# A change to a kernel

A Trainium2 kernel in raw Bass. Each change is traced through the code before it is run; then its result is given, and at the end why.

## The inputs

From the reference program:

~~~python
kernel_name = 'mk_xattn_ffn_d1_seqx_r4_2b3bef'
~~~

The reference program's inputs, by name, type and shape:

~~~text
x: float32 [8, 512, 512]
ctx_2048: float32 [8, 1601, 512]
L0_xattn_wq: float32 [512, 512]
L0_xattn_bq: float32 [512]
L0_xattn_wkv: float32 [1024, 512]
L0_xattn_bkv: float32 [1024]
L0_xattn_wp: float32 [512, 512]
L0_xattn_bp: float32 [512]
L0_ffn_w_gate: float32 [512, 8]
L0_ffn_wi_0: float32 [8, 512, 256]
L0_ffn_wi_1: float32 [8, 512, 256]
L0_ffn_wo: float32 [8, 256, 512]
~~~

## The kernel

This version passes the check below. Parts that the changes do not touch are left out, as marked.

~~~python
import itertools
from contextlib import ExitStack, contextmanager
import concourse.bass as bass
from concourse import mybir
F32 = mybir.dt.float32
F16 = mybir.dt.float16
BF16 = mybir.dt.bfloat16
I32 = mybir.dt.int32
U32 = mybir.dt.uint32
ALU = mybir.AluOpType
ACT = mybir.ActivationFunctionType
AX = mybir.AxisListType
P = 128
B, N, C = 8, 512, 512
M = 1601
H, DH = 16, 32
E, TOPK, FF = 8, 2, 256
CC = C // P
QT = N // P
HB = P // DH
NBLK = H // HB
# ... lines 22 to 82 left out
GROUPS = -(-KT // GROUP)
SLOTS = HB * GROUPS
UNITS = B * NBLK
LAST = UNITS * SLOTS
LAG = 3
NP = 4
KEY_CUTS = [0, 512, 896, 1280, M]
RANGE_TILES = [range(KEY_CUTS[r] // P, -(-KEY_CUTS[r + 1] // P)) for r in range(4)]
STACK_CUTS = [0, KEY_CUTS[3], M]
LATE_GROUP = KEY_CUTS[3] // (GROUP * P)
JOB_ORDER = [("k", 0), ("k", 1), ("v", 0), ("k", 2), ("v", 1), ("k", 3), ("v", 2), ("v", 3)]
FIRST_ORDER = [("k", 0), ("k", 1), ("k", 2), ("v", 0), ("v", 1), ("k", 3), ("v", 2), ("v", 3)]
FIRST_JOBS = [28, 31, 34, 37, 39, 43, 45, 47]
FIRST_QUERIES = [29, 36, 38, 40]
FIRST_CONTEXT = [10, 16, 26, 40]
NRAW = 4
BANKS = 3
SUM_LOW, SUM_HIGH = 0.5, float(2 ** 20)
OUT_HIGH = 1e30
TT = B * N // P
TILES = (B * N * TOPK + E * (P - 1)) // P
assert B * N * TOPK % P == 0
def group_tiles(g):
    return range(GROUP * g, min(GROUP * g + GROUP, KT))
def rows_of(kt):
    return P if kt < KT - 1 else TAIL
def steps_of(job):
    kind, _, r = job
    width = KEY_CUTS[r + 1] - KEY_CUTS[r] if kind == "k" else P
    return [width] * (TERMS * CC * (1 if kind == "k" else len(RANGE_TILES[r])))
OUT_SLOTS = dict(load=-6, bias=-2, round=0, ints=3, flip=4, project=10, stats=24)
OUT_SLOTS_END = dict(load=0, bias=4, round=0, ints=1, turn=2, stats=8)
NORM_SLOTS = dict(centre=0, high=1, low=2, xn_flip=4, xn_store=6, gate=12)
NORM_SLOTS_END = dict(centre=0, high=1, low=2, xn_turn=3, xn_store=3)
QUANT_SLOTS = dict(q_round=0, q_ints=3, q_flip=4)
QUANT_SLOTS_FIRST = dict(q_round=0, q_ints=1, q_turn=2)
FOLLOWS = {
    "gate": dict(logits=1), "project": dict(y=1, x2=2, x2_store=8), "q_project": dict(q_u=1, q_high=4, q_low=5, q_store=8),
    "wp_turn": dict(wp_copy=1), "wp_row": dict(wp_spread=1),
}
FOLLOWS_END = {
    "gate": dict(logits=1), "project": dict(y=1, x2=2, x2_store=3), "turn": dict(turned=1, project=2),
    "xn_turn": dict(xn_copy=1, gate=2), "q_turn": dict(q_turned=1), "q_project": dict(q_u=1, q_high=2, q_low=3, q_store=5),
    "wp_turn": dict(wp_copy=1), "wp_row": dict(wp_spread=1),
}
FIRST, END = -64, LAST + 48
class Plan:
    def __init__(self):
        self.table = {}
        for b in range(B):
            main = b > 0
            at = NBLK * (b - 1) * SLOTS if main else FIRST
            self.put("q_load", b, 0, at)
            self.put("q_aggregate", b, 0, at + (14 if main else 9))
            self.put("q_norm", b, 0, at + (15 if main else 9))
            self.put("q_scales", b, 0, at + (34 if main else 20))
            if main:
                self.put("sx_store", b, 0, at + 36)
                self.put("sx_load", b, 0, at + 43)
            for m in range(QT):
                self.put("q_stats", b, m, at + (6 + 2 * m if main else 6))
                self.put("q_centre", b, m, at + (24 + 2 * m if main else 13))
                self.put("q_amax", b, m, at + (27 + 2 * m if main else 18))
# ... lines 146 to 152 stand in the diff
            self.put("aggregate", b, 0, at + (88 if main else 29))
            self.put("norm", b, 0, at + (88 if main else 29))
            for m in range(QT):
                self.put("amax", b, m, at + (18 + 2 * m if main else 6 + m))
                for name, d in (OUT_SLOTS if main else OUT_SLOTS_END).items():
                    self.put(name, b, m, at + d + (28 + 12 * m if main else 11 + 3 * m))
                for name, d in (NORM_SLOTS if main else NORM_SLOTS_END).items():
# ... lines 160 to 166 stand in the diff
        self.end = {}
        for u in range(UNITS):
            new = [(kind, u, r) for kind, r in (JOB_ORDER if u else FIRST_ORDER)]
            if u == 0:
                for job in new:
                    at = FIRST + FIRST_JOBS[new.index(job)]
                    slices.setdefault(at, []).extend((job, m) for m in range(len(steps_of(job))))
                    self.end[job] = at
                continue
            at = (u - 1) * SLOTS
            load = [len(group_tiles(s % GROUPS)) for s in range(SLOTS)]
            total = sum(sum(steps_of(job)) for job in new)
            slot_end = [sum(load[:s + 1]) * total / sum(load) for s in range(SLOTS)]
            spent = 0
            for job in new:
                for m, step in enumerate(steps_of(job)):
                    spent += step
                    s = at + min(sum(e < spent - 0.5 for e in slot_end), SLOTS - 1)
                    slices.setdefault(s, []).append((job, m))
                self.end[job] = s
        for job, s in self.end.items():
            self.put(job[0] + "_ends", job[1], job[2], s + 1)
            if job[0] == "k" and job[2] >= 2:
                self.put("stack", job[1], job[2] - 2, s + 3)
        for v in range(UNITS):
            self.put("normalise", v, 0, (v + 1) * SLOTS + (16 if v % NBLK == 2 else 5))
            self.put("queries", v, 0, (v - 1) * SLOTS + 16 if v else FIRST + 35)
        for name, x in (("small", 5), ("wq_scale", 11), ("wq_ints", 19), ("wq_turn", 20), ("wq_copy", 27), ("sx_turn", 21),
                        ("sx_copy", 26), ("kv_high_k", 17), ("kv_low_k", 25), ("kv_high_v", 30), ("kv_low_v", 33),
                        ("wp_scale", 48), ("wp_ints", 50), ("wp_row", 50)):
            self.put(name, 0, 0, FIRST + x)
        for half in range(2):
            self.put("wp_turn", 0, half, FIRST + 52 + half)
        self.work, self.bank, self.turn, self.finish = {}, {}, {}, {}
        free_from, count = [FIRST] * BANKS, [0] * BANKS
        waiting, alone_until = [], FIRST
        def start(job, until):
            n = min(range(BANKS), key=lambda n: free_from[n])
            self.bank[job], self.turn[job] = n, count[n]
            count[n] += 1
            free_from[n] = until
        for s in range(FIRST, END):
            inside = 0 <= s < LAST
            for job, m in slices.get(s, []):
                if m == 0:
                    assert min(free_from) <= s, (job, s)
                    start(job, self.end[job] + (3 if inside else 2))
                self.work.setdefault(s, []).append((job, m))
                if m == len(steps_of(job)) - 1:
                    self.finish[job] = len(self.finish) + 1
            for kind in FOLLOWS_END:
                waiting += [(kind, b, m) for b, m in self.at(kind, s)]
            while waiting and min(free_from) <= s and (not inside or alone_until <= s):
                job = waiting.pop(0)
                start(job, s + (4 if inside else 2))
                alone_until = s + 4
                self.finish[job] = len(self.finish) + 1
                self.work.setdefault(s, []).append((job, None))
                for name, d in (FOLLOWS if inside else FOLLOWS_END)[job[0]].items():
                    self.put(name, job[1], job[2], s + d)
        assert not waiting
    def put(self, name, b, m, s):
        assert FIRST <= s < END, (name, b, m, s)
        self.table.setdefault((name, s), []).append((b, m))
    def at(self, name, s):
        return self.table.get((name, s), [])
def attention_pass(nc, k, t):
    plan = Plan()
    with phase(nc) as (block, sem):
# ... lines 236 to 262 left out
        o_flipped, xn_flipped, xq_flipped = sem("a_o_flipped"), [sem(f"a_xn_flipped{n}") for n in range(2)], sem("a_xq_flipped")
# ... lines 264 to 304 left out
            if u == 0 and h == 0:
                eng.wait_ge(first_keys, 16 * by_pool)
        def context_low(eng, b, n):
            r, c = n // CC, n % CC
            a, e = KEY_CUTS[r], KEY_CUTS[r + 1]
            p = b * 4 * CC + n
            eng.wait_ge(ctx_high, p + 1)
            eng.tensor_tensor(t["ctx"][:, 1, c, a:e], t["ctx_raw"][p % NRAW][:, 0:e - a], t["ctx"][:, 0, c, a:e],
                              ALU.subtract).then_inc(ctx_split if p >= CC else first_split, 1)
        @block.sync
        def _(sp):
            def load_queries(v):
                sp.wait_ge(q_out[v % 2], 32 * (v // 2 + 1))
                if v >= 2:
                    sp.wait_ge(scores, SLOTS * (v - 1))
                b, kb = v // NBLK, v % NBLK
                for s in range(TERMS):
                    sp.dma_start(t["q_stack"][v % 2][s * DH:(s + 1) * DH, :, :],
                                 t["q_t"][1 if s == 2 else 0, kb, :, b * N:(b + 1) * N]
                                 .rearrange("(j d) n -> d j n", d=DH)).then_inc(queries_in[v % 2], 16)
            for s in range(FIRST, END):
                for b, _ in plan.at("q_load", s):
                    if b >= 1:
                        for n in range(2):
                            sp.wait_ge(q_out[n], 32 * (NBLK // 2) * b)
                    sp.dma_start(t["xm"][:, :, :],
                                 t["x"][b * N:(b + 1) * N, :].rearrange("(t p) c -> p t c", p=P)).then_inc(q_in, 16)
                    if b == 0:
                        sp.dma_start(wq_raw[:, :, :], t["wq"].rearrange("(t p) c -> p t c", p=P)).then_inc(wq_in, 16)
                        for part in range(2):
                            for c in range(CC):
                                sp.dma_start(kv_raw[c][:, part * C:(part + 1) * C],
                                             t["wkv_t"][c * P:(c + 1) * P, part * C:(part + 1) * C]).then_inc(kv_in, 16)
                for u, h in plan.at("stack", s):
                    stack_keys(sp, u, h, range(HB) if u or h else range(HB // 2), keys_in[h][u % 2])
                for v, _ in plan.at("queries", s):
                    load_queries(v)
                for b, n in plan.at("context_load", s):
                    if b or n >= CC:
                        load_context(sp, b, n, ctx_in)
                    if b == 0 and n == 2 * CC - 1:
                        sp.dma_start(wp_raw[:, :, :], t["wp"].rearrange("(t p) c -> p t c", p=P)).then_inc(wp_in, 16)
                for b, _ in plan.at("sx_store", s):
                    sp.wait_ge(q_scaled, 2 * b + 1)
                    with nc.allow_non_contiguous_dma(reason="one scale for each token"):
                        sp.dma_start(t["sx"][b * N:(b + 1) * N].rearrange("(t p) -> p t", p=P),
                                     t["q_scale"][:, :]).then_inc(sx_out, 16)
                for b, _ in plan.at("sx_load", s):
                    sp.wait_ge(sx_out, 16 * b)
                    wait_freed(sp, ("q_project", b - 1, NBLK - 1))
                    sp.dma_start(t["sx_row"][:, :],
                                 t["sx"][b * N:(b + 1) * N][None, :].to_broadcast([P, N])).then_inc(sx_in, 16)
                for b, kb in plan.at("q_store", s):
                    i = b * NBLK + kb
                    sp.wait_ge(q_low, i + 1)
                    sp.dma_start(t["q_t"][:, kb, :, b * N:(b + 1) * N].rearrange("s p n -> p s n"),
                                 t["q_parts"][i % 2][:, :, :]).then_inc(q_out[i % 2], 16)
                    sp.dma_start(t["q_full"][kb, :, b * N:(b + 1) * N], t["xm"][:, kb, :]).then_inc(q_out[i % 2], 16)
                for b, m in plan.at("q_flip", s):
                    i = b * QT + m
# ... lines 365 to 373 stand in the diff
                    if i >= 1:
                        wait_freed(sp, ("project", (i - 1) // QT, (i - 1) % QT))
                    sp.dma_start_transpose(t["oq_t"][:, :, :], t["oq"][:, :]).then_inc(o_flipped, 16)
                for b, m in plan.at("xn_flip", s):
                    i = b * QT + m
# ... lines 379 to 388 stand in the diff
                        sp.wait_ge(x2_ready, i - 1)
                    else:
                        wait_freed(sp, ("wp_row", 0, 0))
                    sp.dma_start(t["x_in"][i % 2][:, :], token_rows(t["x"], b, m)).then_inc(x_in[i % 2], 16)
                for b, m in plan.at("x2_store", s):
                    sp.wait_ge(x2_ready, b * QT + m + 1)
                    sp.dma_start(token_rows(t["x2"], b, m), t["o_full"][b % 2][:, m, :]).then_inc(x2_out[m], 16)
                for b, m in plan.at("xn_store", s):
                    i = b * QT + m
                    sp.wait_ge(xn_low, i + 1)
                    sp.dma_start(token_rows(t["xn"], b, m),
                                 t["xn_parts"][i % 2][:, :, :].rearrange("p s c -> p (s c)").bitcast(F32)).then_inc(xn_out[i % 2], 16)
            for n in range(2):
                sp.wait_ge(xn_out[n], 16 * B * QT // 2)
        @block.tensor
        def _(pe):
            def do_scores(s):
                v, j, g = s // SLOTS, s % SLOTS // GROUPS, s % GROUPS
                if s >= 2:
                    pe.wait_ge(shifted, s - 1)
                if s % SLOTS == 0:
                    wait_keys(pe, v, 0)
                    pe.wait_ge(queries_in[v % 2], 16 * TERMS * (v // 2 + 1))
                if s % SLOTS == LATE_GROUP:
                    wait_keys(pe, v, 1)
                for n, kt in enumerate(group_tiles(g)):
                    r = rows_of(kt)
                    mm = pe.matmul(t["ps_s"][s % 2][0:r, n * N:(n + 1) * N],
                                   t["k_stack"][v % 2][0:TERMS * DH, j, kt * P:kt * P + r],
                                   t["q_stack"][v % 2][0:TERMS * DH, j, :], start=True, stop=True)
                mm.then_inc(scores, 1)
            def begin(job):
                if plan.turn[job] >= 1:
                    pe.wait_ge(freed(job), plan.turn[job])
            def project_keys(job, m):
                _, u, r = job
                c, term = m // TERMS, m % TERMS
                w_part, x_part = (0, 0, 1)[term], (0, 1, 0)[term]
                c0, a, e = u % NBLK * P, KEY_CUTS[r], KEY_CUTS[r + 1]
                if m == 0:
                    begin(job)
                    if u == 0 and r == 0:
                        pe.wait_ge(kv_low, CC)
                    wait_split(pe, CC * (4 * (u // NBLK) + r + 1))
                mm = pe.matmul(bank(job)[:, 0:e - a], t["wkv"][:, w_part, c, c0:c0 + P], t["ctx"][:, x_part, c, a:e],
                               start=(m == 0), stop=(m == TERMS * CC - 1))
                if m == TERMS * CC - 1:
                    mm.then_inc(projected, 1)
            def project_values(job, m):
                _, u, r = job
                n, m = m // (TERMS * CC), m % (TERMS * CC)
                kt = RANGE_TILES[r][n]
                c0 = C + u % NBLK * P
                c, term = m // TERMS, m % TERMS
                w_part, x_part = (0, 0, 1)[term], (0, 1, 0)[term]
                if n == 0 and m == 0:
                    begin(job)
                    if u == 0 and r == 0:
                        pe.wait_ge(kv_low, 2 * CC)
                    if u == 0 and r == 3:
                        pe.wait_ge(padded, 1)
                mm = pe.matmul(bank(job)[:, n * P:(n + 1) * P], t["ctx"][:, x_part, c, kt * P:(kt + 1) * P],
                               t["wkv"][:, w_part, c, c0:c0 + P], start=(m == 0), stop=(m == TERMS * CC - 1))
                if n == len(RANGE_TILES[r]) - 1 and m == TERMS * CC - 1:
                    mm.then_inc(projected, 1)
            def turn_outputs(job):
                _, b, m = job
                begin(job)
                pe.wait_ge(o_ints, b * QT + m + 1)
                ps = bank(job)[:, :].bitcast(BF16)
                for c in range(CC):
                    mm = pe.transpose(ps[:, c * P:(c + 1) * P], t["oq"][:, c * P:(c + 1) * P], k["idb"][:, :])
                mm.then_inc(projected, 1)
            def project_outputs(job):
                _, b, m = job
                begin(job)
                if b + 1 < B:
                    pe.wait_ge(o_flipped, 16 * (b * QT + m + 1))
                else:
                    wait_freed(pe, ("turn", b, m))
                for c in range(CC):
                    mm = pe.matmul(bank(job)[:, :], t["oq_t"][:, c, :], t["wp_t"][:, c, :], start=(c == 0),
                                   stop=(c == CC - 1))
                mm.then_inc(projected, 1)
            def turn_normed(job):
                _, b, m = job
                i = b * QT + m
                begin(job)
                pe.wait_ge(xn_low, i + 1)
                ps = bank(job)[:, :].bitcast(F16)
                for part in range(2):
                    for c in range(CC):
                        at = (part * CC + c) * P
                        mm = pe.transpose(ps[:, at:at + P], t["xn_parts"][i % 2][:, part, c * P:(c + 1) * P],
                                          k["id16"][:, :])
                mm.then_inc(projected, 1)
            def project_gate(job):
# ... lines 486 to 492 stand in the diff
                    for c in range(CC):
                        mm = pe.matmul(bank(job)[:, 0:2 * E], t["xn_t"][(b * QT + m) % 2][:, part, c, :], t["gate"][:, c, :],
                                       start=(part == 0 and c == 0), stop=(part == 1 and c == CC - 1))
                mm.then_inc(projected, 1)
            def turn_queries(job):
                _, b, m = job
                begin(job)
                pe.wait_ge(q_ints, b * QT + m + 1)
                ps = bank(job)[:, :].bitcast(BF16)
                for c in range(CC):
                    mm = pe.transpose(ps[:, c * P:(c + 1) * P], t["xq"][:, c * P:(c + 1) * P], k["idb"][:, :])
                mm.then_inc(projected, 1)
            def project_queries(job):
                _, b, kb = job
                begin(job)
# ... lines 508 to 514 stand in the diff
                    mm = pe.matmul(bank(job)[:, :], t["wq_t"][:, c, kb * P:(kb + 1) * P], t["xq_t"][:, c, :],
                                   start=(c == 0), stop=(c == CC - 1))
                mm.then_inc(projected, 1)
            def do_values(s):
                v, j, g = s // SLOTS, s % SLOTS // GROUPS, s % GROUPS
                head = s // GROUPS
                pe.wait_ge(lows, s + 1)
                if g == 0 and head >= 1:
                    pe.wait_ge(out_copied, head)
                p_high = t["p"][s % NP][:, :].bitcast(BF16).rearrange("p (n two) -> p n two", two=2)[:, :, 1]
                for n, kt in enumerate(group_tiles(g)):
                    r = rows_of(kt)
                    if j == 0 and kt * P in KEY_CUTS:
                        wait_freed(pe, ("v", v, KEY_CUTS.index(kt * P)))
                    val = t["v"][v % 2][0:r, kt, j, :]
                    for low, part in enumerate((p_high, t["p_low"][s % NP])):
                        for q in range(QT):
                            mm = pe.matmul(t["ps_o"][:, q * VC:(q + 1) * VC],
                                           part[0:r, n * N + q * P:n * N + (q + 1) * P], val,
                                           start=(g == 0 and n == 0 and low == 0 and q == 0),
                                           stop=(kt == KT - 1 and low == 1), skip_group_check=True)
                mm.then_inc(used, 1)
            def turn_wp(job):
                _, _, half = job
                begin(job)
                pe.wait_ge(wp_ints, 2)
                ps = bank(job)[:, :].bitcast(BF16)
                for c in range(2):
                    for n in range(CC):
                        mm = pe.transpose(ps[:, c * C + n * P:c * C + (n + 1) * P],
                                          w_q[1][n // 2][:, n % 2, (2 * half + c) * P:(2 * half + c + 1) * P],
                                          k["idb"][:, :])
                mm.then_inc(projected, 1)
            def spread_wp(job):
                begin(job)
                pe.wait_ge(wp_rounded, 1)
                for n in range(CC):
                    mm = pe.matmul(bank(job)[:, n * P:(n + 1) * P], k["ones"][:, :], wp_diag[:, n, :], start=True,
                                   stop=True)
                mm.then_inc(projected, 1)
            for s in range(FIRST, END):
                if 0 <= s < LAST:
                    do_scores(s)
                for _ in plan.at("sx_turn", s):
                    pe.wait_ge(sx_cut, 1)
                    for m in range(QT):
                        mm = pe.matmul(t["ps_o"][:, m * P:(m + 1) * P], k["ones"][:, :], sx_diag[:, m, :], start=True,
                                       stop=True)
                    mm.then_inc(sx_turned, 1)
                for _ in plan.at("wq_turn", s):
                    pe.wait_ge(wq_ints, 2)
                    for c in range(CC):
                        for n in range(CC):
                            mm = pe.transpose(wq_ps[:, c, n * P:(n + 1) * P],
                                              w_q[0][n // 2][:, n % 2, c * P:(c + 1) * P], k["idb"][:, :])
                    mm.then_inc(wq_turned, 1)
                for job, m in plan.work.get(s, []):
                    if job[0] == "k":
                        project_keys(job, m)
                    elif job[0] == "v":
                        project_values(job, m)
# ... lines 576 to 594 left out
        def _(act):
# ... lines 596 to 606 left out
            def keys_high(u, r):
# ... lines 608 to 615 left out
                act.activation(t["k_parts"][:, 0, a:e], bank(("k", u, r))[:, 0:e - a], ACT.Identity,
                               bias=t["bk"][:, u % NBLK:u % NBLK + 1]).then_inc(highs, 1)
            def values_high(u, r):
                tiles = RANGE_TILES[r]
                wait_matmuls(act, ("v", u, r))
                if u >= 2 and r == 0:
                    act.wait_ge(used, SLOTS * (u - 1))
# ... lines 623 to 626 left out
                act.wait_ge(used, GROUPS * (head + 1))
                if j == 0 and v >= 2:
                    act.wait_ge(out_ready, v - 1)
                act.copy(t["o_sums"][v % 2][:, j, :, :],
                         t["ps_o"][:, 0:QT * VC].rearrange("p (q c) -> p q c", q=QT)).then_inc(out_copied, 1)
            def context_high(b, n):
                p = b * 4 * CC + n
                r, c = n // CC, n % CC
                a, e = KEY_CUTS[r], KEY_CUTS[r + 1]
                if p < CC:
                    act.wait_ge(first_in[p], 16)
                else:
                    act.wait_ge(ctx_in[p % NRAW], 16 * (p // NRAW))
                if b >= 1 and c == 0:
                    wait_matmuls(act, ("v", NBLK * b - 1, r))
                act.copy(t["ctx"][:, 0, c, a:e], t["ctx_raw"][p % NRAW][:, 0:e - a]).then_inc(ctx_high, 1)
            def split_high(part):
                for c in range(CC):
                    act.wait_ge(kv_in, 16 * (part * CC + c + 1))
                    act.mul(t["wkv"][:, 0, c, part * C:(part + 1) * C], kv_raw[c][:, part * C:(part + 1) * C],
                            WSCALE).then_inc(kv_high, 1)
            def weight_ints(n, raw, rounded, ints):
                act.wait_ge(rounded, 1)
                for half in range(2):
                    act.activation(w_q[n][half][:, :, :], raw[:, 2 * half:2 * half + 2, :], ACT.Identity,
                                   bias=t["unround"][:, 0:1]).then_inc(ints, 1)
            with nc.allow_non_contiguous_dma(reason="one bias for each partition"):
                act.dma_start(t["bk"][:, :], t["bkv"][0:C].rearrange("(k p) -> p k", p=P)).then_inc(biases_in, 16)
                act.dma_start(t["bq"][:, :], t["bq_in"].rearrange("(k p) -> p k", p=P)).then_inc(biases_in, 16)
            act.dma_start(t["gate_raw"][:, :, :], t["w_gate"].rearrange("(c p) e -> p c e", p=P)).then_inc(rows_in, 16)
            act.dma_start(t["bv_row"][:, :], t["bkv"][C:2 * C][None, :].to_broadcast([P, C])).then_inc(rows_in, 16)
            act.dma_start(t["bp_row"][:, :], t["bp"][None, :].to_broadcast([P, C])).then_inc(rows_in, 16)
            for s in range(FIRST, END):
                for _ in plan.at("kv_high_k", s):
                    split_high(0)
                for _ in plan.at("kv_high_v", s):
                    split_high(1)
                for _ in plan.at("wq_ints", s):
                    weight_ints(0, wq_raw, wq_rounded, wq_ints)
                for _ in plan.at("wp_ints", s):
                    weight_ints(1, wp_raw, wp_rounded, wp_ints)
                if s > LAG and (s - LAG) % GROUPS == 0 and s <= LAST + LAG:
                    copy_out((s - LAG) // GROUPS - 1)
                if 0 <= s < LAST:
                    exponentials(s)
                for u, r in plan.at("k_ends", s):
                    keys_high(u, r)
                for u, r in plan.at("v_ends", s):
                    values_high(u, r)
                for b, n in plan.at("context", s):
                    context_high(b, n)
                for b, m in plan.at("q_centre", s):
                    act.wait_ge(q_rooted, b + 1)
                    act.activation(t["xm"][:, m, :], t["xm"][:, m, :], ACT.Identity,
                                   bias=t["q_nmean"][:, m:m + 1]).then_inc(q_centred, 1)
                for b, m in plan.at("q_round", s):
                    act.wait_ge(q_scaled, 2 * b + 2)
                    act.activation(t["xm"][:, m, :], t["xm"][:, m, :], ACT.Identity, bias=t["toround"][:, 0:1],
                                   scale=t["q_mul"][:, m:m + 1]).then_inc(q_rounded, 1)
                for b, m in plan.at("q_ints", s):
# ... lines 687 to 693 stand in the diff
                                   bias=t["unround"][:, 0:1]).then_inc(q_ints, 1)
                for b, m in plan.at("q_turned", s):
                    job = ("q_turn", b, m)
                    wait_matmuls(act, job)
                    act.copy(t["xq_t"][:, :, m * P:(m + 1) * P],
                             bank(job)[:, :].bitcast(BF16)[:, 0:C].rearrange("p (c n) -> p c n", c=CC)).then_inc(freed(job), 1)
                for b, kb in plan.at("q_high", s):
                    i = b * NBLK + kb
                    wait_freed(act, ("q_project", b, kb))
                    if i >= 2:
                        act.wait_ge(q_out[i % 2], 32 * (i // 2))
                    act.activation(t["q_parts"][i % 2][:, 0, :], t["xm"][:, kb, :], ACT.Identity,
                                   bias=t["bq"][:, kb:kb + 1]).then_inc(q_high, 1)
                for b, m in plan.at("round", s):
                    act.wait_ge(scaled, b + 1)
                    act.activation(t["o_full"][b % 2][:, m, :], t["o_full"][b % 2][:, m, :], ACT.Identity,
                                   bias=t["toround"][:, 0:1], scale=t["o_mul"][:, m:m + 1]).then_inc(rounded, 1)
                for b, m in plan.at("ints", s):
                    i = b * QT + m
                    act.wait_ge(rounded, i + 1)
                    if i > QT * (B - 1):
                        wait_matmuls(act, ("turn", B - 1, m - 1))
                    elif i >= 1:
                        act.wait_ge(o_flipped, 16 * i)
                    act.activation(t["oq"][:, :], t["o_full"][b % 2][:, m, :], ACT.Identity,
                                   bias=t["unround"][:, 0:1]).then_inc(o_ints, 1)
                for b, m in plan.at("turned", s):
                    i = b * QT + m
                    job = ("turn", b, m)
                    wait_matmuls(act, job)
                    if i >= 1:
                        wait_matmuls(act, ("project", (i - 1) // QT, (i - 1) % QT))
                    act.copy(t["oq_t"][:, :, :],
                             bank(job)[:, :].bitcast(BF16)[:, 0:C].rearrange("p (c n) -> p c n", c=CC)).then_inc(freed(job), 1)
                for b, m in plan.at("centre", s):
                    act.wait_ge(rooted, b + 1)
                    act.wait_ge(x2_out[m], 16 * (b + 1))
                    act.activation(t["o_full"][b % 2][:, m, :], t["o_full"][b % 2][:, m, :], ACT.Identity,
                                   bias=t["nmean"][:, m:m + 1]).then_inc(centred, 1)
                for b, m in plan.at("high", s):
                    i = b * QT + m
                    act.wait_ge(centred, i + 1)
# ... lines 736 to 742 stand in the diff
                                   scale=t["rstd"][:, m:m + 1]).then_inc(xn_high, 1)
                for b, m in plan.at("xn_copy", s):
                    i = b * QT + m
                    job = ("xn_turn", b, m)
                    wait_matmuls(act, job)
                    if i >= 2:
                        wait_matmuls(act, ("gate", (i - 2) // QT, (i - 2) % QT))
                    act.copy(t["xn_t"][i % 2][:, :, :, :].rearrange("p s c n -> p (s c n)"),
                             bank(job)[:, :].bitcast(F16)).then_inc(freed(job), 1)
        @block.vector
        def _(dve):
            done = Steps(dve, dve_step)
            def low_probabilities(s):
                g = s % GROUPS
                tiles = group_tiles(g)
                r, n = rows_of(tiles[-1]), len(tiles) * N
                dve.wait_ge(shifted, s + 1)
                full = t["p"][s % NP][0:r, 0:n]
                high = full.bitcast(BF16).rearrange("p (n two) -> p n two", two=2)[:, :, 1]
                dve.tensor_tensor(t["p_low"][s % NP][0:r, 0:n], full, high, ALU.subtract).then_inc(lows, 1)
            def keys_low(u, r):
                job = ("k", u, r)
                a, e = KEY_CUTS[r], KEY_CUTS[r + 1]
                dve.wait_ge(highs, high_of("k", u, r))
                dve.scalar_tensor_tensor(out=t["k_parts"][:, 1, a:e], in0=bank(job)[:, 0:e - a],
                                         scalar=t["bk"][:, u % NBLK:u % NBLK + 1], in1=t["k_parts"][:, 0, a:e],
                                         op0=ALU.add, op1=ALU.subtract).then_inc(freed(job), 1)
            def values_low(u, r):
                job = ("v", u, r)
                tiles = RANGE_TILES[r]
                v = t["v"][u % 2][:, tiles[0]:tiles[-1] + 1, :, :].rearrange("p t h c -> p (t h) c")
                dve.wait_ge(highs, high_of("v", u, r))
                dve.tensor_tensor(v[:, :, DH:2 * DH],
                                  bank(job)[:, 0:len(tiles) * P].rearrange("p (t d) -> p t d", d=DH),
                                  v[:, :, 0:DH], ALU.subtract).then_inc(freed(job), 1)
            def invert(v):
                dve.wait_ge(out_copied, HB * (v + 1))
                dve.reciprocal(t["o_inv"][:, v, :, :], t["o_sums"][v % 2][:, :, :, 2 * DH]).then_inc(inverted, 1)
            def guess_inverse(var, v, rstd):
                done(dve.tensor_scalar(v, var, EPS, None, ALU.add))
                return dve.tensor_scalar(rstd.bitcast(I32), v.bitcast(I32), -0.5, float(0x5F3759DF), ALU.mult, ALU.add)
            dve.memset(t["ctx"][:, :, :, M:KT * P], 0.0).then_inc(padded, 1)
            dve.memset(t["unround"][:, :], -ROUND)
            dve.memset(t["toround"][:, :], ROUND)
            for n in range(2):
                last = dve.memset(t["v"][n][:, :, :, 2 * DH], WSCALE)
            done(last)
            def weight_scale(n, raw, loaded, rounded):
                dve.wait_ge(loaded, 16)
                amax, scale, inv = t["w_amax"][:, n, :], t["w_scale"][:, n, :], t["w_inv"][:, n, :]
                done(dve.tensor_reduce(amax, raw[:, :, :], AX.X, ALU.max, apply_absolute_value=True))
                done(dve.tensor_scalar(scale, amax, 1.0 / QMAX, 1e-8, ALU.mult, ALU.max))
                done(dve.reciprocal(inv, scale))
                for c in range(CC):
                    last = dve.tensor_scalar(raw[:, c, :], raw[:, c, :], t["w_inv"][:, n, c:c + 1], QMAX, ALU.mult,
                                             ALU.min)
                if n == 0:
                    last = dve.tensor_copy(t["sq"][:, :], scale)
                else:
                    for c in range(CC):
                        last = dve.tensor_scalar(wp_diag[:, c, :], k["id32"][:, :], t["w_scale"][:, n, c:c + 1], None,
# ... lines 804 to 806 left out
            def split_low(part):
                for c in range(CC):
                    a, e = part * C, (part + 1) * C
                    dve.wait_ge(kv_high, part * CC + c + 1)
# ... lines 811 to 814 left out
            for s in range(FIRST, END):
# ... lines 816 to 855 left out
                if s > LAG + 2 and (s - LAG - 2) % SLOTS == 0 and s <= LAST + LAG + 2:
                    invert((s - LAG - 2) // SLOTS - 1)
# ... lines 858 to 895 left out
                for b, kb in plan.at("q_u", s):
                    job = ("q_project", b, kb)
# ... lines 898 to 900 left out
                    dve.scalar_tensor_tensor(out=t["xm"][:, kb, :], in0=bank(job)[:, :], scalar=t["sq"][:, kb:kb + 1],
                                             in1=t["sx_row"][:, :], op0=ALU.mult, op1=ALU.mult).then_inc(freed(job), 1)
                for b, kb in plan.at("q_low", s):
                    i = b * NBLK + kb
                    dve.wait_ge(q_high, i + 1)
                    dve.scalar_tensor_tensor(out=t["q_parts"][i % 2][:, 1, :], in0=t["xm"][:, kb, :],
                                             scalar=t["bq"][:, kb:kb + 1], in1=t["q_parts"][i % 2][:, 0, :],
                                             op0=ALU.add, op1=ALU.subtract).then_inc(q_low, 1)
                for b, m in plan.at("amax", s):
                    dve.wait_ge(out_ready, NBLK * (b + 1))
# ... lines 911 to 935 left out
                for b, m in plan.at("low", s):
# ... lines 937 to 939 left out
                    dve.scalar_tensor_tensor(out=t["xn_parts"][i % 2][:, 1, :], in0=t["o_full"][b % 2][:, m, :],
                                             scalar=t["rstd"][:, m:m + 1], in1=t["xn_parts"][i % 2][:, 0, :],
# ... lines 942 to 949 left out
        def _(pool):
            out_done = Steps(pool, out_step)
            def normalise(v):
                b, kb = v // NBLK, v % NBLK
                sums, out = t["o_sums"][v % 2], t["o_full"][b % 2][:, :, kb * P:(kb + 1) * P]
                heads = out.rearrange("p q (j d) -> p j q d", d=DH)
                pool.wait_ge(out_copied, HB * (v + 1))
                if kb == 0 and b >= 2:
# ... lines 958 to 962 left out
                pool.tensor_tensor(out, out, t["bv_row"][:, None, kb * P:(kb + 1) * P].to_broadcast([P, QT, P]),
# ... lines 964 to 974 left out
            for s in range(FIRST, END):
# ... lines 976 to 1013 left out
def attention(nc, k, t):
    with ExitStack() as held:
# ... lines 1016 to 1029 left out
        t["xn_parts"] = [sb(f"xn_parts{n}", [P, 2, C], F16) for n in range(2)]
        t["xn_t"] = [sb(f"xn_t{n}", [P, 2, CC, P], F16) for n in range(2)]
        t["xm"], t["xq"], t["xq_t"] = sb("xm", [P, QT, C]), sb("xq", [P, C], BF16), sb("xq_t", [P, CC, N], BF16)
# ... lines 1033 to 1072 left out
def attention_with_maximum(nc, k, t):
    ROUNDS = [range(0, 8), range(8, KT)]
    with ExitStack() as held:
# ... lines 1076 to 1091 left out
        with nc.Fori(0, B) as b, nc.Fori(0, NBLK) as kb, phase(nc) as (block, sem):
# ... lines 1093 to 1100 left out
            def _(sp):
                sp.dma_start(ctx[:, :, :], t["ctx_t"][bass.ds(b, 1), :, :].rearrange("a (c p) n -> p (a c) n", p=P)).then_inc(loaded, 16)
                for n in range(2):
                    sp.dma_start(w[:, n, :, :], t["wkv_t"][:, bass.ds(kb * P + n * C, P)].rearrange("(c p) f -> p c f", p=P)).then_inc(loaded, 16)
                with nc.allow_non_contiguous_dma(reason="one bias for each partition"):
                    sp.dma_start(bk[:, :], t["bkv"][bass.ds(kb * P, P)].rearrange("(p a) -> p a", a=1)).then_inc(loaded, 16)
                sp.dma_start(bv[:, :], t["bkv"][bass.ds(kb * P + C, P)][None, :].to_broadcast([P, P])).then_inc(loaded, 16)
                with nc.allow_non_contiguous_dma(reason="one bias for each partition"):
                    sp.dma_start(bq[:, :], t["bq_in"][bass.ds(kb * P, P)].rearrange("(p a) -> p a", a=1)).then_inc(loaded, 16)
                sp.dma_start(q_t[:, :], t["q_full"][bass.ds(kb, 1), :, bass.ds(b * N, N)].rearrange("a p n -> (a p) n")).then_inc(loaded, 16)
                sp.wait_ge(biased, 1)
                sp.dma_start(t["o"][bass.ds(b * N, N), bass.ds(kb * P, P)].rearrange("(t p) c -> p t c", p=P), out[:, :, :]).then_inc(stored, 16)
# ... lines 1113 to 1202 left out
def project_outputs(nc, k, t):
    with ExitStack() as held:
# ... lines 1205 to 1219 left out
        with nc.Fori(0, B // ROUNDS) as i, phase(nc) as (block, sem):
# ... lines 1221 to 1348 left out
            def _(pe):
# ... lines 1350 to 1369 left out
                for n in range(ROUNDS):
# ... lines 1371 to 1388 left out
                    for m in range(QT):
                        for part in range(2):
                            for c in range(CC):
                                last = pe.matmul(ps_g[:, m * 2 * E:(m + 1) * 2 * E],
                                                 parts_t[:, part, c, m * P:(m + 1) * P], t["gate"][:, c, :],
                                                 start=(part == 0 and c == 0), stop=(part == 1 and c == CC - 1))
# ... lines 1395 to 1399 left out
def route(nc, k, t):
    with ExitStack() as held, phase(nc) as (block, sem):
# ... lines 1402 to 1404 left out
        def weight_piece(e, n, part):
            return t["wi"][:, e, part, 2 * n:2 * n + 2, :] if n < 2 else t["wo"][:, e, part, :, :]
# ... lines 1407 to 1442 left out
        before = sb("before", [P, P])
# ... lines 1444 to 1642 left out
def run_experts(nc, k, t):
    with ExitStack() as held, phase(nc) as (block, sem):
# ... lines 1645 to 1707 left out
        def _(pe):
# ... lines 1709 to 1728 left out
            def turn_inner(n):
# ... lines 1730 to 1732 left out
                for part in range(2):
                    for m in range(MB):
                        at = (part * MB + m) * P
                        last = pe.transpose(ps_i[n % 2][:, at:at + P], parts[n % 2][:, part, m * P:(m + 1) * P],
# ... lines 1737 to 1824 left out
def program(nc, x, ctx_t, wq, bq, wkv_t, bkv, wp, bp, w_gate, wi_0, wi_1, w_out, out):
# ... lines 1826 to 1829 left out
    for name, shape, dt in (
        ("q_full", (NBLK, P, B * N), F32),
        ("q_t", (2, NBLK, P, B * N), F16),
# ... lines 1833 to 1839 left out
    with ExitStack() as held:
# ... lines 1841 to 1847 left out
        with ExitStack() as outputs:
# ... lines 1849 to 1852 left out
            with ExitStack() as early:
                t["wkv"] = sbuf(nc, early, "wkv", [P, 2, CC, 2 * C], F16)
                t["wq_t"] = sbuf(nc, early, "wq_t", [P, CC, C], BF16)
                t["bk"], t["bv_row"] = sbuf(nc, early, "bk", [P, NBLK], F32), sbuf(nc, early, "bv_row", [P, C], F32)
                t["sq"], t["bq"] = (sbuf(nc, early, n, [P, NBLK], F32) for n in ("sq", "bq"))
# ... lines 1858 to 1888 left out
~~~

## The check

Each version is built for the chip and then run in the instruction-level simulator with its race detector on. The run must end, and the outputs must be finite and agree with the reference within bounds. A version can fail by a data race, a semaphore race, a deadlock, NaN or inf, wrong values, a read of memory that it has not written, or a refusal by the build. The simulator fills memory that was never written with NaN and refuses most reads of bytes that still belong to an earlier tile.

## Change 1, to the kernel above

~~~diff
--- before.py
+++ after.py
@@ -146,7 +146,7 @@
                 for name, d in (QUANT_SLOTS if main else QUANT_SLOTS_FIRST).items():
                     self.put(name, b, m, at + d + (36 + 12 * m if main else 21 + m))
             for kb in range(NBLK):
-                self.put("q_project", b, kb, at + (82 + 4 * kb if main else FIRST_QUERIES[kb]))
+                self.put("q_project", b, kb, at + (82 + 6 * kb if main else FIRST_QUERIES[kb]))
             at = NBLK * (b + 1) * SLOTS
             main = b + 1 < B
             self.put("scales", b, 0, at + (26 if main else 10))
@@ -160,7 +160,7 @@
                     self.put(name, b, m, at + d + (100 + 8 * m if main else 30 + 3 * m))
             for r in range(4):
                 for c in range(CC):
-                    at = (NBLK * b - 2) * SLOTS + 14 + 7 * r + (0, 2, 3, 5)[c] if b else FIRST + FIRST_CONTEXT[r]
+                    at = (NBLK * b - 2) * SLOTS + (12, 19, 25, 31)[r] + (0, 2, 3, 5)[c] if b else FIRST + FIRST_CONTEXT[r]
                     self.put("context", b, CC * r + c, at)
                     self.put("context_load", b, CC * r + c, at - 6 if b else FIRST + (0, 4, 12, 42)[r])
         slices = {}
@@ -365,9 +365,7 @@
                     sp.wait_ge(q_ints, i + 1)
                     if m == 0:
                         wait_freed(sp, ("q_project", b - 1, NBLK - 1))
-                    for c in range(CC):
-                        sp.dma_start_transpose(t["xq_t"][:, c, m * P:(m + 1) * P],
-                                               t["xq"][:, c * P:(c + 1) * P]).then_inc(xq_flipped, 16)
+                    sp.dma_start_transpose(t["xq_t"][:, :, m * P:(m + 1) * P], t["xq"][:, :]).then_inc(xq_flipped, 16)
                 for b, m in plan.at("flip", s):
                     i = b * QT + m
                     sp.wait_ge(o_ints, i + 1)
@@ -379,10 +377,8 @@
                     sp.wait_ge(xn_low, i + 1)
                     if i >= 2:
                         wait_freed(sp, ("gate", (i - 2) // QT, (i - 2) % QT))
-                    for part in range(2):
-                        for c in range(CC):
-                            sp.dma_start_transpose(t["xn_t"][i % 2][:, part, c, :],
-                                                   t["xn_parts"][i % 2][:, part, c * P:(c + 1) * P]).then_inc(xn_flipped[i % 2], 16)
+                    sp.dma_start_transpose(t["xn_t"][i % 2][:, :, :, :].rearrange("p s c n -> p (s c) n"),
+                                           t["xn_parts"][i % 2][:, :, :].rearrange("p s c -> p (s c)")).then_inc(xn_flipped[i % 2], 16)
                 for b, m in plan.at("load", s):
                     i = b * QT + m
                     if i >= 2:
@@ -486,7 +482,7 @@
                 _, b, m = job
                 begin(job)
                 if b + 1 < B:
-                    pe.wait_ge(xn_flipped[m % 2], 16 * 2 * CC * ((b * QT + m) // 2 + 1))
+                    pe.wait_ge(xn_flipped[m % 2], 16 * ((b * QT + m) // 2 + 1))
                 else:
                     wait_freed(pe, ("xn_turn", b, m))
                 for part in range(2):
@@ -508,7 +504,7 @@
                 if b == 0 and kb == 0:
                     pe.wait_ge(wq_copied, 1)
                 if b:
-                    pe.wait_ge(xq_flipped, 16 * CC * QT * b)
+                    pe.wait_ge(xq_flipped, 16 * QT * b)
                 else:
                     wait_freed(pe, ("q_turn", b, QT - 1))
                 for c in range(CC):
@@ -687,7 +683,7 @@
                     i = b * QT + m
                     act.wait_ge(q_rounded, i + 1)
                     if i > QT:
-                        act.wait_ge(xq_flipped, 16 * CC * (i - QT))
+                        act.wait_ge(xq_flipped, 16 * (i - QT))
                     elif i >= 1:
                         wait_matmuls(act, ("q_turn", 0, i - 1))
                     act.activation(t["xq"][:, :], t["xm"][:, m, :], ACT.Identity,
@@ -736,7 +732,7 @@
                     if i >= 2:
                         act.wait_ge(xn_out[i % 2], 16 * (i // 2))
                         if i - 2 < QT * (B - 1):
-                            act.wait_ge(xn_flipped[i % 2], 16 * 2 * CC * (i // 2))
+                            act.wait_ge(xn_flipped[i % 2], 16 * (i // 2))
                         else:
                             wait_matmuls(act, ("xn_turn", B - 1, m - 2))
                     act.activation(t["xn_parts"][i % 2][:, 0, :], t["o_full"][b % 2][:, m, :], ACT.Identity,
~~~

### Trace

1. Hunks in order.
   - Hunk 1: `q_project` spacing for b >= 1 goes from 4 to 6 slots. This moves projection banks and the following q_u, q_high, q_low and q_store slots.
   - Hunk 2: `context` offsets 14+7r become (12, 19, 25, 31)[r]. `context_load` stays 6 slots ahead. It touches `ctx`, `ctx_raw`, ctx_in, ctx_high.
   - Hunk 3: four transposing DMAs into `xq_t` become one.
   - Hunk 4: eight into `xn_t[i % 2]` become one.
   - Hunk 5: gate wait on `xn_flipped`, factor 2*CC removed.
   - Hunk 6: query projection wait on `xq_flipped`, factor CC removed.
   - Hunk 7: the same for `q_ints`.
   - Hunk 8: the same for `high`.

2. Sizes. NBLK = 16/4 = 4 and KT = 13 (ceil of 1601/128). GROUP and TERMS are in left-out lines. Two keys tiles per group gives GROUPS = 7 and SLOTS = 28, which fits eight PSUM banks: ps_s 2x2, ps_o 1, BANKS 3. TERMS = 3 matches the three-entry tuples. These values are used below as inferred.

3. Can the bank allocator assert or push a projection late? A unit's job costs divided by 12 are 512, 384, 512, 384, 384, 321, 384, 384, total 3265, spread over 52 load units. The cumulative loads are 8.15, 14.27, 22.42, 28.54, 34.66, 39.77, 45.88, 52. The ends fall in slots 4, 7, 11, 15, 18, 21, 24, 27. Starts fall in 0, 4, 7, 11, 15, 18, 21, 24. Holding a bank until end+3 gives intervals [0,7), [4,10), [7,14), [11,18), [15,21), [18,24), [21,27), [24,30). At every slot at most two are live, for example 0-1: old v3 and k0; 7: k1 and v0; 24: v2 and v3. The third bank serves one extra job, and `alone_until = s + 4` equals its holding time. So `assert min(free_from) <= s` holds, and an extra job waits only for another extra job.

4. Which extra jobs meet? Modulo 112: projects at 38, 50, 62, 74; gates at 0, 8, 16, 24; q_projects now at 82, 88, 94, 100. All gaps are at least 4, so each starts in its own slot.

5. Does the later last projection deadlock SP? In a slot SP runs `q_load` before `q_store`, and `q_load` of the next b waits `32 * (NBLK // 2) * b` on both q_out. The stores are at start+8: 90, 96, 102, 108. The next q_load is at 112. The store for kb 3 is therefore issued first, by four slots, and the wait can be met. For b = 1 these are absolute slots 90..108 against 112; for b = 7 they are 762..780 and no next load exists.

6. `queries` for v = 4b sits at (4b-1)*28+16, relative 100. It needs `32 * (v // 2 + 1)` = 32(2b+1) on q_out[0], which is block kb 0, stored at 90. v = 4b+1 is at 128 and needs kb 1, stored at 96. Could kb 2's increments stand in for kb 0's? `q_high` of i waits `q_out[i % 2], 32 * (i // 2)`, so kb 2's store cannot be issued until both kb 0 stores completed. That wait keeps the count unambiguous.

7. Other users of the moved job. `sx_load` (43) and `q_flip` m = 0 (40) of the next batch wait the freed of kb 3, whose q_u is at 101 of the former batch. `q_low` at 105 waits `q_high` at 104, which waits q_u's freed at 101. The order on each engine queue agrees with these directions.

8. Context: is `ctx` overwritten while read? ACT waits `wait_matmuls(act, ("v", NBLK * b - 1, r))` at c == 0. The v jobs of that unit end at 11, 18, 24, 27 and the new slots are 12, 19, 25, 31: each after the PE work it waits for. Key job r ends earlier on the same PE queue (4, 7, 15, 21), and the Trainium skill says matmuls complete in program order, so the v wait covers the k reads. Ranges start at 0, 512, 896, 1280, all multiples of 128, so no v tile crosses into another range. At slot 25 `values_high` of v2 comes before the context loop in ACT code, so its work is not trapped behind.

9. Are the low parts written only after the matmuls? `context_low` waits `ctx_high, p + 1`, which follows the ACT wait. PE readers of the next unit use `wait_split(pe, CC * (4 * (u // NBLK) + r + 1))`. k jobs there start at 28, 32, 39, 46, while the high copies finish at slots 17, 24, 30, 36. Readers come well later, and the count in the wait is unchanged.

10. The raw ring: NRAW = 4. The load of p is at context(p)-6. For r = 2 loads are at 19, 21, 22, 24, and contexts of p-4 are at 19, 21, 22, 24. Formerly the load came one slot after; now it is the same slot. For r = 3: loads 25, 27, 28, 30 against contexts 25, 27, 28, 30. `load_context` is left out, so its wait for the former reader is not visible. If it waits on the split count, SP pauses until GpSimd's low pass. Could GpSimd or ACT need a later SP instruction first? In mod-112 terms these slots are 75..86. Transposes of outputs are at 32..68, of queries at 40..76, x loads at 22..58, stack loads in unit slots 18 and 24 ahead of `context_load` in SP's slot code. The query flip at 76 serves a matmul at 82, and x2_store at 82 serves `centre` at 124. Nothing that ACT, PE or DVE waits for around 75..86 lies behind those SP waits, so a short stall breaks no cycle. Data safety rests on the unseen wait, which goes by p rather than by slot where its sibling `context_high` shows it.

11. The `xq` transpose. Input [128, 512], output `t["xq_t"][:, :, m * P:(m + 1) * P]` is [128, 4, 128] with middle step 512. The passing `sp.dma_start_transpose(t["oq_t"][:, :, :], t["oq"][:, :])` fixes the meaning: out[p, c, n] = in[n, c*128+p], the same as the removed four copies. The difference is the strided middle dim. Partition comes from dim 0; dtype is BF16, two bytes; start offset m*256 bytes meets the 32-byte rule; destination is SBUF; issuer is SP. The Trainium skill's transpose constraints are met, and it states none against a middle step.

12. The `xn` transpose. `xn_parts` [P, 2, 512] F16 merges to [P, 1024], contiguous. `xn_t` [P, 2, 4, 128] merges to [P, 8, 128], contiguous. Block s*4+c takes columns (s*4+c)*128, matching `part, c * P`. All transposes remain on SP, one stream, so the cross-stream corruption does not arise.

13. Counts of `xq_flipped`. For b = 1, m = 1: i = 5, wait 16*1, one flip issued. b = 4, m = 2: i = 18, wait 16*14; earlier flips 3*4+2 = 14. b = 7, m = 3: i = 31, 16*27; earlier 6*4+3 = 27. Projection: 16*4*b, flips through b = 4b. Flip i needs `q_ints` i+1, which needs the preceding flip, so one is in flight and no increment is ambiguous.

14. Counts of `xn_flipped[i % 2]`, QT even so m and i share parity. Gate i = 0: 16; i = 5: 16*3, flips 1, 3, 5; i = 27: 16*14. `high` at i = 2: 16*1; i = 29: i-2 = 27 < 28, 16*14, flips 1..27 odd = 14. i = 30 uses the turn instead. `high` i waits for flip i-2, so same-parity flips never overlap.

15. Weighing. Schedule asserts, SP order, context hazards and semaphore totals all close from printed lines, apart from the unseen load_context wait. The riskiest new access is the single strided write to `xq_t`; its readers are closed by `pe.wait_ge(xq_flipped, 16 * QT * b)`, and its overwrite by `wait_freed(sp, ("q_project", b - 1, NBLK - 1))`. What remains is a builder limit on that shape or on eight blocks. The forecast is a pass.

Verdict before the run: it passes the check (chance of passing: 83 in 100).

### Result

The version passed the check.

## Why change 1 passed

A near version deadlocked:

~~~text
DeadlockException: Deadlock detected!
simulate(): machine quiescent with 6 timeline(s) still parked — deadlock:
  Core 0: SP waits for an instruction of its own.
  The program has branches, so an instruction said to be still to come may never run.
  Core 0: SP is stuck at I-343 (DMACopy, kernel.py:330): a_q_out1 (Sem158) is 96 and must be >= 128. SP I-345 (DMACopy, kernel.py:360) would add 16, but comes 1 instruction after this wait, on the same engine; 25 more instructions would add to it.
[cut]
~~~

From that version to this one:

~~~diff
--- before.py
+++ after.py
@@ -147,5 +147,5 @@
                     self.put(name, b, m, at + d + (36 + 12 * m if main else 21 + m))
             for kb in range(NBLK):
-                self.put("q_project", b, kb, at + (82 + 8 * kb if main else FIRST_QUERIES[kb]))
+                self.put("q_project", b, kb, at + (82 + 6 * kb if main else FIRST_QUERIES[kb]))
             at = NBLK * (b + 1) * SLOTS
             main = b + 1 < B
~~~

The tightest place is SP's own order around `q_load`. `q_load` for batch b waits `sp.wait_ge(q_out[n], 32 * (NBLK // 2) * b)` on both semaphores, and the stores that meet it are issued by the same SP program. Code rule: the last block's `q_store` must come before the next batch's `q_load`. `FOLLOWS` puts `q_store` 8 slots after the projection's start, and the next `q_load` stands 112 slots after this batch's. `82 + 6 * kb` starts block 3 at 100 and stores it at 108, four slots early.

The near version differs only in `82 + 8 * kb`: start 106, store 114, two slots late. For the load of batch 2 the wait is 32 * 2 * 2 = 128. By then `a_q_out1` holds 64 from batch 0 and 32 from batch 1's block 1, which is the 96 of the message. The missing 32 are the two DMAs of block 3's store, and SP I-345 comes one instruction after the wait on the same engine.

The merged transposes each keep one increment of 16, and the counts in all their waits are divided by the matching 4 or 8. The new context slots 12, 19, 25 follow v ends 11, 18, 24, and 31 follows 27.

The trace in hindsight. The forecast was right. Step 5 decided it: stores at 90, 96, 102, 108 against a load at 112, which is exactly the order that the near version broke. One sentence of step 10 is too wide: by its own slots the query flip at 76 is behind the context load at 75 on SP, and PE waits for that flip at 82, so something waited for in 75..86 does lie behind such a load; the pass shows that no cycle came of it. Step 2 inferred 28 slots per unit because the group size is left out; the counts 96 and 128 fit the 112-slot batch built on it. Step 10 rested on `load_context`, whose wait is not printed; the pass shows no race or deadlock from loading in the same slot as the earlier copy. The doubt left in step 15, a builder limit on the strided or eight-block transpose, is settled for the build and simulator only; a chip run was not made.

To carry over. When a change respaces work in a static slot schedule, add the follow-up offset to the last item and check that its store is still issued before any wait on the same queue that counts it.
